# A change to a kernel

A Trainium2 kernel in raw Bass. Each change is traced through the code before it is run; then its result is given, and at the end why.

## The inputs

The reference program's inputs, by name, type and shape:

~~~text
x: float32 [8, 128, 512]
ctx_4096: float32 [8, 128, 512]
fside_Bx32xSxS2_0: float32 [8, 32, 128, 128]
mask_BxSxS2_bk0: bool [8, 128, 128]
L0_attn_up_w: float32 [128, 512]
L0_attn_gate_w: float32 [128, 512]
L0_attn_local_point: float32 [128]
L0_attn_local_approx_output: float32 [512, 128]
L0_attn_fuse_weight: float32 [512, 128, 6]
L0_attn_discount_factor: float32 [6]
L0_attn_ffn_gate_w: float32 [1248, 512]
L0_attn_ffn_up_w: float32 [1248, 512]
L0_attn_ffn_down_w: float32 [512, 1248]
L0_xattn_Wq: float32 [512, 4096]
L0_xattn_Wk: float32 [512, 4096]
L0_xattn_Wv: float32 [512, 4096]
L0_xattn_Wo: float32 [4096, 512]
L0_ffn_W_org: float32 [512, 512]
L0_ffn_lora_down: float32 [8, 512, 64]
L0_ffn_lora_up: float32 [8, 64, 512]
L0_ffn_lora_keys: float32 [8, 128]
L0_ffn_Wq: float32 [128, 512]
L1_attn_qkv_w: float32 [12288, 512]
L1_attn_out_w: float32 [512, 4096]
L1_attn_gate_w: float32 [4096, 512]
L1_attn_norm_w: float32 [4096]
L1_xattn_Wq: float32 [512, 512]
L1_xattn_Wk: float32 [512, 128]
L1_xattn_Wv: float32 [512, 128]
L1_xattn_Wo: float32 [512, 512]
L1_ffn_weight_q3: int8 [8192, 12]
L1_ffn_weight_norm: float32 [8192, 1]
L1_ffn_bias: float32 [512]
~~~

## The kernel

This version passes the check below. Parts that the changes do not touch are left out, as marked.

~~~python
import numpy as np
import concourse.bass as bass
from concourse import mybir
from contextlib import ExitStack
FP32 = mybir.dt.float32
F32R = mybir.dt.float32r
I32 = mybir.dt.int32
U8 = mybir.dt.uint8
ACT = mybir.ActivationFunctionType
ALU = mybir.AluOpType
AX = mybir.AxisListType
P = 128
B, S, D = 8, 128, 512
T = B * S
KC = D // P
HALF = T // 2
HB = B // 2
NSLOT, PIECE = 5, 1024
TAYLOR = 7
FG = 5
FPAD = FG * 256
HG = 16
E, R = 8, 64
KVH, GQ, HD = 8, 4, 16
EPS = 1e-5
MASKED = 1e30
PJ_PER = dict(ln=B, taylor=4, ffn=FG * 8, l0x=HG * 16, l0f=8, l1a=HG * 20, l1xv=4, l1x=4 * KC, l1f=4)
PJ_ORDER = ["ln0", "taylor", "ffn", "ln1", "l0x", "ln2", "l0f", "ln3", "l1a", "ln4", "l1xv", "l1x", "l1f", "ln5"]
# ... lines 29 to 33 left out
L0X_STEPS = [("T", 0), ("F", 0), ("V", 0), ("T", 1), ("F", 1), ("O", 0), ("V", 1), ("T", 2), ("F", 2), ("O", 1),
             ("V", 2), ("T", 3), ("F", 3), ("O", 2), ("V", 3), ("F", 4), ("S", 0), ("O", 3), ("F", 5), ("F", 6),
             ("F", 7)]
L1A_STEPS = [("F", 0), ("V", 0), ("F", 1), ("O", 0), ("V", 1), ("F", 2), ("O", 1), ("V", 2), ("F", 3), ("O", 2),
             ("V", 3), ("F", 4), ("O", 3), ("F", 5), ("S", 0), ("F", 6), ("F", 7), ("F", 8), ("F", 9)]
def halves(engine, groups, half):
    last = groups - 1
# ... lines 41 to 50 left out
    pair(B // 2 - 1, False, True)
def starts(order, per):
    at, out = 0, {}
    for name in order:
        out[name] = at
# ... lines 56 to 62 stand in the diff
TP = dict(l0x=0, l1x=HG * B)
SLOT = dict(
    taylor=[0] * 5,
    ffn=[1, 1, 1],
    l0x=[1 + FG, 1 + FG, 1 + FG, 1],
    l0f=[1 + FG + HG, 1 + FG + HG, 1 + FG + HG, 1 + HG, 1],
    l0f_up=2 + FG + HG,
    l1a=[3 + FG + HG, 2 + FG + HG, 2 + FG + HG, 2 + HG, 2],
    l1x=[3 + FG + 2 * HG, 2 + FG + 2 * HG, 2 + FG + 2 * HG, 2 + 2 * HG, 2 + HG],
    l1x_o=[3 + FG + 2 * HG, 3 + 2 * HG],
)
def build(nc, a):
    ctx = ExitStack()
    with ctx:
        def sb(name, shape, dt=FP32):
            return ctx.enter_context(nc.sbuf_tensor(name, shape, dt))
        def psum(name):
            return ctx.enter_context(nc.psum_tensor(name, [P, 512], FP32))
        def sem(name):
            return ctx.enter_context(nc.semaphore(name))
        RAW = sb("raw", [P, NSLOT, PIECE])
        WH = sb("w_hi", [P, NSLOT, PIECE], F32R)
        WL = sb("w_lo", [P, NSLOT, PIECE], F32R)
        X = sb("x", [P, B, D])
        XTH = sb("xt_hi", [P, KC, T], F32R)
        XTL = sb("xt_lo", [P, KC, T], F32R)
        with ExitStack() as shared:
            Y = shared.enter_context(nc.sbuf_tensor("y", [P, B, D], FP32))
            SQ = shared.enter_context(nc.sbuf_tensor("sumsq", [P, B, 256], FP32))
            G = shared.enter_context(nc.sbuf_tensor("gate", [P, 2, 512], FP32))
            F = shared.enter_context(nc.sbuf_tensor("silu", [P, 2, 512], FP32))
# ... lines 94 to 99 stand in the diff
            FS = shared.enter_context(nc.sbuf_tensor("side", [P, 2, HB, 2, S], FP32))
        KXH = sb("keys_hi", [P, 2, 512], F32R)
        KXL = sb("keys_lo", [P, 2, 512], F32R)
        with ExitStack() as shared:
            M = shared.enter_context(nc.sbuf_tensor("mask_bias", [P, B, S], FP32))
            MI = shared.enter_context(nc.sbuf_tensor("mask_int", [P, B, S // 4], I32))
            QI = shared.enter_context(nc.sbuf_tensor("q3_int", [P, 4, 64, 3], I32))
        VP = sb("values_padded", [P, 2, PIECE], F32R)
        PR = sb("probs", [P, 2, 512])
# ... lines 109 to 123 left out
        CE = sb("coef_exp", [P, 6])
# ... lines 125 to 147 left out
        pj = [psum("pj0"), psum("pj1")]
        sc = [psum("sc0"), psum("sc1")]
        tp = psum("tp")
        pv = psum("pv")
        ou = [psum("ou0"), psum("ou1")]
        consts_in, x_in, fs_in, mask_in = sem("consts_in"), sem("x_in"), [sem("fs_in0"), sem("fs_in1")], sem("mask_in")
        dt_in, out_done = sem("dt_in"), sem("out_done")
        w_in = [sem(f"w_in{s}") for s in range(NSLOT)]
        ta_used = sem("ta_used")
        w_hi = [sem(f"w_hi{s}") for s in range(NSLOT)]
        w_ready = [sem(f"w_ready{s}") for s in range(NSLOT)]
        dve_gate = sem("dve_gate")
        c_in, c_hi, c_ready = [sem("c_in0"), sem("c_in1")], sem("c_hi"), sem("c_ready")
        passed = sem("passed")
        ln_stat, ln_aggr, ln_var, ln_std, ln_rstd, ln_x = (sem(n) for n in
            ("ln_stat", "ln_aggr", "ln_var", "ln_std", "ln_rstd", "ln_x"))
        pj_full, pj_hi, pj_done = sem("pj_full"), sem("pj_hi"), sem("pj_done")
        ou_full, x_done = sem("ou_full"), sem("x_done")
        sc_full, sc_done = sem("sc_full"), sem("sc_done")
        tp_full, pt_hi, tp_done = sem("tp_full"), sem("pt_hi"), sem("tp_done")
        pv_full, ct_hi, pv_done = sem("pv_full"), sem("ct_hi"), sem("pv_done")
        ce_ready, ta_d, ta_k, ta_t, ta_hi, ta_lo = (sem(n) for n in
            ("ce_ready", "ta_d", "ta_k", "ta_t", "ta_hi", "ta_lo"))
        ff_sg, ff_hi, ff_lo = (sem(n) for n in ("ff_sg", "ff_hi", "ff_lo"))
        m_ready, fm_ready = sem("m_ready"), [sem("fm_ready0"), sem("fm_ready1")]
# ... lines 173 to 181 stand in the diff
            ("kr_full", "kr_hi", "kr_lo", "kx_ready", "lx_max", "lx_nm", "lx_exp", "lx_rc", "lx_on"))
        dq, w_deq, bias_added = sem("dq"), sem("w_deq"), sem("bias_added")
        def f32(ap):
            return ap.bitcast(FP32)
        def wslot(t, s, cols):
# ... lines 187 to 198 stand in the diff
            return t[:, m * 512:(m + 1) * 512]
        def q1(t, c):
            return t[:, c * 256:(c + 1) * 256]
        V1 = 1024
        PT1 = V1 + B * P
# ... lines 204 to 207 left out
        TY = [FSF[:, n * 512:(n + 1) * 512] for n in range(4)]
# ... lines 209 to 212 left out
        SG = PR[:, 0, :]
        def part(t, j):
            return t[:, j // 2, (j % 2) * 256:(j % 2 + 1) * 256]
        def score(j):
            return sc[j // 2][:, (j % 2) * 256:(j % 2 + 1) * 256]
        def turned_probs(j):
            return tp[:, (j % 2) * 256:(j % 2 + 1) * 256]
        def nth(base, i, per, j):
            return i * per + (base + j), (base + j) % 2
# ... lines 222 to 226 left out
        def _(sp):
# ... lines 228 to 238 left out
            for dst, name in zip(CONSTS, CONSTS_IN):
                sp.dma_start(dst, a[name]).then_inc(consts_in, 16)
# ... lines 241 to 264 left out
            with sp.Fori(0, HG) as i:
                for s in range(NSLOT):
                    load(s, i + SLOT["l1a"][s], a["l1a_w"][bass.ds(i, 1), s].rearrange("a p n -> (a p) n"))
                sp.wait_ge(sc_done, i * B + 2 + SC["l1a"])
# ... lines 269 to 271 left out
            sp.wait_ge(la_gflo, HG * B)
# ... lines 273 to 276 left out
            for b in range(B):
                sp.wait_ge(x_done, OU["l1f"] + b + 1)
# ... lines 279 to 281 left out
        def _(pool):
            def hold(*waits):
                for s, v in waits:
                    pool.wait_ge(s, v)
                pool.sem_inc(passed, 1)
            def split(s, k, free=None):
                pool.wait_ge(w_in[s], k * 16 + 16)
                hold(*([free] if free else []))
                pool.tensor_tensor(WH[:, s, :], RAW[:, s, :], ONE[:].broadcast_to((P, PIECE)), ALU.mult).then_inc(w_hi[s], 1)
                pool.wait_ge(w_hi[s], k + 1)
                pool.tensor_tensor(WL[:, s, :], RAW[:, s, :], f32(WH[:, s, :]), ALU.subtract).then_inc(w_ready[s], 1)
            def split_ctx(n):
                for c in range(KC):
                    src = FSF[:, (c % 2) * T:(c % 2 + 1) * T]
                    pool.wait_ge(c_in[c % 2], 16 * (2 * n + c // 2 + 1))
                    pool.tensor_tensor(CH[:, c, :], src, ONE[:].broadcast_to((P, T)), ALU.mult).then_inc(c_hi, 1)
                    pool.wait_ge(c_hi, KC * n + c + 1)
                    pool.tensor_tensor(CL[:, c, :], src, f32(CH[:, c, :]), ALU.subtract).then_inc(c_ready, 1)
# ... lines 300 to 325 left out
            pool.memset(Y[:], 0.0).then_inc(y_zero, 1)
            pool.memset(SQ[:], 0.0).then_inc(y_zero, 1)
# ... lines 328 to 345 left out
            def pair(i, first, last):
                def pad_values(bb):
                    hold((pv_full, i * 16 + (PV["l1x"] + 8 * bb - 8)))
                    for t, pad in zip((AH, AL), PADS[bb % 2]):
                        src = f32(t[:, bass.ds(i * 256 + (V1 + bb * P), P)]).rearrange("p (k w) -> p k w", w=HD)
                        pool.tensor_tensor(pad.rearrange("p (k w) -> p k w", w=P)[:, :, 0:HD], src,
                                           ONE[:].unsqueeze(2).broadcast_to((P, KVH, HD)), ALU.mult).then_inc(pad_ready, 1)
                def block_keys(n, part):
# ... lines 354 to 357 left out
                    pool.tensor_tensor(kx[:, n % 2, :].rearrange("p (j s) -> p j s", j=GQ),
                                       keys.unsqueeze(1).broadcast_to((P, GQ, S)),
                                       BM[:].unsqueeze(2).broadcast_to((P, GQ, S)), ALU.mult).then_inc(kx_ready, 1)
# ... lines 361 to 365 left out
                for m in range(16):
                    hold((lx_rc, i * 16 + (m + 1)))
                    p = PR[:, m % 2, :].rearrange("p (h s) -> p h s", h=GQ)
                    pool.tensor_tensor(p, p, RC[:, m % 2 * GQ:(m % 2 + 1) * GQ].unsqueeze(2).broadcast_to((P, GQ, S)),
                                       ALU.mult).then_inc(lx_pn, 1)
# ... lines 371 to 378 left out
        def _(pe):
            def mm3(out, w, x, first=True, last=True):
                (wh, wl), (xh, xl) = w, x
                pe.matmul(out, wh, xh, start=first, stop=False)
                pe.matmul(out, wh, xl, start=False, stop=False)
                return pe.matmul(out, wl, xh, start=False, stop=last)
            def pj_free(n):
                if not isinstance(n, int) or n >= 2:
                    pe.wait_ge(pj_done, n - 1)
# ... lines 388 to 390 left out
            def layer_norm(l):
                for b in range(B):
# ... lines 393 to 397 left out
                    last.then_inc(pj_full, 1)
            def project(fill, w, x, width=512):
# ... lines 400 to 403 left out
                last.then_inc(pj_full, 1)
            def both(ts, f):
                return tuple(f(t) for t in ts)
            XT, C, W, A = (XTH, XTL), (CH, CL), (WH, WL), (AH, AL)
# ... lines 408 to 461 left out
            def l0x_half(now, before):
                for kind, n in L0X_STEPS:
                    if kind in "FS" and now:
                        i, hf = now
                    elif kind in "TVO" and before:
# ... lines 467 to 470 left out
                    if kind == "F" and n < 4:
                        s, x = ((0, XT), (1, C))[n // 2]
                        if hf == 0 and n % 2 == 0:
                            ready(s, i + SLOT["l0x"][s])
                        project(nth(PJ["l0x"], i, 16, hf * 8 + n), wcols(s, n % 2), wide(x, hf))
                    elif kind == "F":
                        if hf == 0 and n == 4:
                            ready(2, i + SLOT["l0x"][2])
                        project(nth(PJ["l0x"], i, 16, hf * 8 + n), rows(C, hf * HB + n - 4), wcols(2, 0, 256, 256), 256)
                    elif kind == "S":
                        pe.wait_ge(pj_done, i * 16 + (PJ["l0x"] + hf * 8 + 4))
# ... lines 482 to 490 stand in the diff
                        pe.wait_ge(tp_done, t + 2)
                        for h in range(2):
                            last = pe.transpose(turned_probs(n)[:, h * S:(h + 1) * S],
                                                part(PR, n)[:, h * S:(h + 1) * S], IDN[:])
                        last.then_inc(tp_full, 1)
                    elif kind == "V":
                        if n == 0:
                            pe.wait_ge(pj_done, i * 16 + (PJ["l0x"] + hf * 8 + 8))
# ... lines 499 to 507 stand in the diff
                        if hf == 0 and n == 0:
                            ready(3, i + SLOT["l0x"][3])
                        pe.wait_ge(pv_done, t + 2)
                        ou_free(m)
                        for h in range(2):
                            last = mm3(ou[bank][:], both(A, lambda t: tile_b(t)[:, h * S:(h + 1) * S]),
# ... lines 514 to 519 left out
            for b in range(B):
                n, bank = nth(OU["l0f"], 0, 0, b)
                pe.wait_ge(pj_done, PJ["ln2"] + b + 1)
                ou_free(n)
                for c in range(KC):
                    last = mm3(ou[bank][:], rows(XT, b)(c), wrows(0)(c), c == 0, c == KC - 1)
# ... lines 526 to 540 left out
            for hf in range(2):
# ... lines 542 to 547 left out
                for b in range(HB):
                    n, bank = nth(OU["l0f"], 0, 0, B + hf * HB + b)
                    ou_free(n)
                    for e in range(KC):
                        s = 4 if e < 2 else 0
                        last = mm3(ou[bank][:], both(A, lambda t: grp(t, e)[:, b * S:(b + 1) * S]),
# ... lines 554 to 556 left out
            def l1a_half(now, before):
                for kind, n in L1A_STEPS:
                    if kind in "FS" and now:
                        i, hf = now
                    elif kind in "VO" and before:
# ... lines 562 to 565 left out
                    if kind == "F" and n < 6:
                        s = (0, 1, 3)[n // 2]
                        if hf == 0 and n % 2 == 0:
                            ready(s, i + SLOT["l1a"][s])
                        project(nth(PJ["l1a"], i, 20, hf * 10 + n), wcols(s, n % 2), wide(XT, hf))
                    elif kind == "F":
                        if hf == 0 and n == 6:
# ... lines 573 to 595 stand in the diff
                        if hf == 0 and n == 0:
                            ready(4, i + SLOT["l1a"][4])
                        pe.wait_ge(la_gflo, t + 1)
                        ou_free(m)
                        for h in range(2):
                            last = mm3(ou[bank][:], both(A, lambda t: tile_b(t)[:, h * S:(h + 1) * S]),
# ... lines 602 to 604 left out
            pe.wait_ge(la_sqa, HG * B + 2)
# ... lines 606 to 610 left out
            ready(4, SLOT["l1x"][4])
            pe.wait_ge(c_ready, 2 * KC)
            for hf in range(2):
                project(nth(PJ["l1xv"], 0, 0, hf), wcols(4, 0), wide(C, hf))
            for s in (2, 3):
                ready(s, SLOT["l1x"][s])
            pe.wait_ge(sc_done, 2 + SC["l1x"])
            pe.wait_ge(x_done, OU["l1x"])
            for hf in range(2):
                if hf:
                    for f in range(2):
# ... lines 622 to 625 left out
                        last.then_inc(pj_full, 1)
# ... lines 627 to 635 left out
            def pair(i, first, last):
# ... lines 637 to 640 left out
                def scores(m):
                    bb, c, u = m // 8 % 2, m // 2 % 4, m % 2
                    n, bank = nth(SC["l1x"], i, 16, m)
                    if m % 16 in (0, 2, 4, 6):
                        pe.wait_ge(pj_done, i * KC + (PJ["l1x"] + m // 16 * KC + c + 1))
# ... lines 646 to 649 left out
                    mm3(sc[bank][:], both(A, lambda t: q1(t, c)[r, bb * S:(bb + 1) * S]),
                        both((KXH, KXL), lambda t: t[r, (m // 2) % 2, :])).then_inc(sc_full, 1)
                def transposes(m):
                    n, bank = nth(TP["l1x"], i, 16, m)
                    pe.wait_ge(lx_pn, i * 16 + (m + 1))
                    pe.wait_ge(tp_done, n + 2)
# ... lines 656 to 658 left out
                def values(m):
# ... lines 660 to 666 left out
                    pe.wait_ge(tp_done, n + 3)
                    mm3(out[:], tuple(t[:, 112 * k:112 * k + P] for t in PADS[bb % 2]),
                        both(A, lambda t: t[:, PT1 + bank * 512:PT1 + (bank + 1) * 512]),
                        k == 0, k == 7).then_inc(pv_full, 1)
                def output(bb):
                    pe.wait_ge(on_done, i * 2 + (2 + bb))
                    pe.wait_ge(x_done, i * 2 + (OU["l1x"] + bb))
# ... lines 674 to 701 left out
            for c in range(KC):
# ... lines 703 to 706 left out
                last.then_inc(pj_full, 1)
            layer_norm(5)
            for b in range(B):
                n, bank = nth(OU["l1f"], 0, 0, b)
                pe.wait_ge(pj_done, PJ["ln5"] + b + 1)
# ... lines 712 to 716 left out
        def _(act):
            def hi(fill, dst, src, scale=1.0):
                act.wait_ge(pj_full, fill[0] + 1)
                act.activation(dst, src, ACT.Copy, scale=scale).then_inc(pj_hi, 1)
# ... lines 721 to 726 left out
            act.sem_inc(lx_exp, 2)
            act.sem_inc(la_sq, 1)
            act.wait_ge(consts_in, 16 * len(CONSTS))
            act.activation(CE[:], DC[:], ACT.Exp, scale=-1.0).then_inc(ce_ready, 1)
            layer_norm(0)
            for hf in range(2):
                for m in range(TAYLOR):
# ... lines 734 to 736 left out
                    act.activation(grp(AH, m), TY[3 * (m % 2)], ACT.Copy,
                                   scale=CE[:, m - 1:m] if m else 1.0).then_inc(ta_hi, 1)
            def ffn_half(now, before):
                for kind, f in FFN_STEPS:
                    if kind == "F" and now:
# ... lines 742 to 744 left out
                        if f % 2 == 0:
                            act.wait_ge(pj_full, n + 1)
                            act.wait_ge(pj_done, n)
                            act.activation(SG, pj[bank][:], ACT.Sigmoid).then_inc(ff_sg, 1)
                        else:
                            act.wait_ge(pj_done, n + 1)
                            if j == 0:
                                act.wait_ge(ou_full, i * B + (OU["ffn"] + hf * HB - HB))
# ... lines 753 to 758 stand in the diff
                        i, hf = now
                    elif kind in "TV" and before:
                        i, hf = before
                        t = i * B + (hf * HB + n)
                    else:
                        continue
                    def exps(j):
                        act.wait_ge(sx_nm, i * B + (hf * HB + j + 9))
                        for h in range(2):
                            p = part(PR, j)[:, h * S:(h + 1) * S]
                            last = act.activation(p, p, ACT.Exp, bias=NM[:, j, h:h + 1], accum_out=SU[:, j, h:h + 1])
                        last.then_inc(sx_exp, 1)
# ... lines 771 to 780 stand in the diff
                        exps(0)
# ... lines 782 to 788 stand in the diff
                        act.activation(tile_b(AH), pv[:, 0:256], ACT.Copy).then_inc(ct_hi, 1)
            halves(act, HG, l0x_half)
            layer_norm(2)
            act.wait_ge(lf_v, 3)
            act.activation(LS[:], sc[1][0:B, 0:E], ACT.Exp, bias=LSM[:, 1:2], scale=P ** -0.5,
                           accum_out=LSM[:, 2:3]).then_inc(lf_a, 1)
            for hf in range(2):
                if hf:
                    act.wait_ge(ou_full, OU["l0f"] + B + HB)
                for e in range(KC):
                    n, bank = nth(PJ["l0f"], 0, 0, hf * 4 + e)
                    act.wait_ge(pj_done, n + 1)
                    act.activation(grp(AH, e), TY[bank], ACT.Copy).then_inc(lf_hi, 1)
# ... lines 802 to 817 stand in the diff
                    elif kind == "V" and before:
                        i, hf = before
                        t = i * B + (hf * HB + n)
                    else:
                        continue
                    if kind == "F":
                        m, bank = nth(PJ["l1a"], i, 20, hf * 10 + n)
                        act.wait_ge(pj_full, m + 1)
                        if n in (4, 5):
                            act.wait_ge(pv_done, i * B + (PV["l1a"] + hf * HB + 1))
# ... lines 828 to 844 stand in the diff
                        act.activation(SQT[bank], pv[:, 0:256], ACT.Square).then_inc(la_sq, 1)
# ... lines 846 to 853 stand in the diff
            layer_norm(4)
            for hf in range(2):
                if hf:
                    for f in range(2):
                        fill = nth(PJ["l1xv"], 0, 0, 2 + f)
                        hi(fill, AH[:, V1 + f * HALF:V1 + (f + 1) * HALF], pj[fill[1]][:])
                act.wait_ge(kr_full, hf + 1)
                for m, bank in enumerate(key_banks[hf]):
                    act.activation(CH[:, m, hf * HALF:(hf + 1) * HALF], bank[:], ACT.Copy).then_inc(kr_hi, 1)
            for s in range(2, 4):
                act.wait_ge(w_in[s], (SLOT["l1x_o"][s - 2] + 1) * 16)
                act.activation(WH[:, s, :], RAW[:, s, :], ACT.Copy).then_inc(w_hi[s], 1)
            def pair(i, first, last):
                def queries(f):
                    fill = nth(PJ["l1x"], i, KC, f)
                    hi(fill, q1(AH, f % KC), pj[fill[1]][:, 0:256])
                def exps(m):
                    n, bank = nth(0, i, 16, m)
                    act.wait_ge(lx_nm, n + 1)
                    for h in range(GQ):
                        at = bank * GQ + h
# ... lines 875 to 878 left out
                def heads(bb):
                    act.wait_ge(pv_full, i * 16 + (PV["l1x"] + 8 * bb + 8))
                    act.wait_ge(ou_full, i * 2 + (OU["l1x"] + bb))
                    act.activation(AH[:, ON1:ON1 + 512], (pv, ou[1])[bb % 2][:], ACT.Copy).then_inc(lx_on, 1)
# ... lines 883 to 886 left out
                for m in range(16):
# ... lines 888 to 895 left out
                    act.wait_ge(pv_full, i * 16 + (PV["l1x"] + m - 1))
                    act.activation(AH[:, PT1 + bank * 512:PT1 + (bank + 1) * 512], tp[:], ACT.Copy).then_inc(pt_hi, 1)
# ... lines 898 to 904 left out
            for c in range(KC):
                fill = nth(PJ["l1f"], 0, 0, c)
# ... lines 907 to 909 left out
        def _(dve):
            def lo(fill, hi_at, dst, src, hi_part, scale=None):
                dve.wait_ge(pj_hi, hi_at + 1)
                if scale is None:
                    dve.tensor_tensor(dst, src, f32(hi_part), ALU.subtract).then_inc(pj_done, 1)
                else:
                    dve.scalar_tensor_tensor(dst, src, scale, f32(hi_part), ALU.mult, ALU.subtract).then_inc(pj_done, 1)
            def add_output(n, bank, dst):
                dve.wait_ge(ou_full, n + 1)
                dve.tensor_tensor(dst, dst, ou[bank][:], ALU.add).then_inc(x_done, 1)
# ... lines 920 to 925 left out
            def layer_norm(l):
                if l == 4:
                    dve.wait_ge(la_y, B)
                elif l:
                    dve.wait_ge(x_done, OU[{1: "l0x", 2: "l0f", 3: "l1a", 5: "l1f"}[l]])
# ... lines 931 to 942 left out
                def turned(b):
                    n, bank = nth(PJ[f"ln{l}"], 0, 0, b)
                    at = (slice(None), slice(None), slice(b * S, (b + 1) * S))
                    lo((n, bank), HI[f"ln{l}"] + b, XTL[at], pj[bank][:].rearrange("p (c s) -> p c s", c=KC), XTH[at])
                for b in range(B):
                    if b >= 2:
                        dve.wait_ge(pj_full, PJ[f"ln{l}"] + b - 1)
                    dve.tensor_scalar(PR[:, b % 2, :], X[:, b, :], MV[:, b, 0:1], RS[:, b:b + 1],
                                      ALU.subtract, ALU.mult).then_inc(ln_x, 1)
# ... lines 952 to 955 left out
            def dequantise():
# ... lines 957 to 966 left out
                dve.wait_ge(w_ready[0], SLOT["l1x"][0] + 1)
                dve.wait_ge(w_ready[1], SLOT["l1x"][1] + 1)
# ... lines 969 to 981 left out
                step(dve.tensor_scalar(wf, wf, 1.0 / 7.0, None, ALU.mult))
                step(dve.tensor_tensor(wg, wg, QN2[:].unsqueeze(2).broadcast_to((P, 64, 32)), ALU.mult))
                dve.tensor_tensor(wg, wg, norm.unsqueeze(2).broadcast_to((P, 64, 32)), ALU.subtract).then_inc(w_deq, 1)
            dve.sem_inc(sc_done, 2)
# ... lines 986 to 992 stand in the diff
            dve.wait_ge(ce_ready, 1)
            layer_norm(0)
            def taylor_outputs(hf):
                for b in range(HB):
# ... lines 997 to 999 left out
            for hf in range(2):
                up, delta, keep = TY[0], TY[1], TY[2]
                n0, bank0 = nth(PJ["taylor"], 0, 0, 2 * hf)
                dve.wait_ge(pj_full, n0 + 1)
                if hf:
                    dve.wait_ge(ta_lo, TAYLOR)
                dve.tensor_copy(up, pj[bank0][:]).then_inc(ta_t, 1)
                dve.wait_ge(pj_full, n0 + 2)
                dve.wait_ge(ta_t, hf * TAYLOR + 1)
                dve.tensor_scalar(delta, pj[1 - bank0][:], LP[:], None, ALU.subtract).then_inc(ta_d, 1)
                dve.wait_ge(ta_d, hf + 1)
                dve.tensor_scalar(keep, delta, -2.5, None, ALU.is_ge).then_inc(pj_done, 1)
                dve.wait_ge(pj_done, n0 + 1)
                dve.scalar_tensor_tensor(keep, delta, 2.5, keep, ALU.is_le, ALU.mult).then_inc(pj_done, 1)
                if hf:
                    taylor_outputs(0)
                for m in range(TAYLOR):
                    if m + 1 < TAYLOR:
                        src, dst = TY[3 * (m % 2)], TY[3 * ((m + 1) % 2)]
# ... lines 1019 to 1021 left out
                        if m + 1 == 5:
                            dve.tensor_tensor(dst, src, delta, ALU.mult).then_inc(ta_k, 1)
                            dve.wait_ge(ta_k, hf + 1)
                            dve.tensor_tensor(dst, dst, keep, ALU.mult).then_inc(ta_t, 1)
                        else:
                            dve.tensor_tensor(dst, src, delta, ALU.mult).then_inc(ta_t, 1)
                    dve.wait_ge(ta_hi, hf * TAYLOR + m + 1)
                    if m:
                        dve.scalar_tensor_tensor(grp(AL, m), TY[3 * (m % 2)], CE[:, m - 1:m], f32(grp(AH, m)),
                                                 ALU.mult, ALU.subtract).then_inc(ta_lo, 1)
                    else:
                        dve.tensor_tensor(grp(AL, m), TY[0], f32(grp(AH, m)), ALU.subtract).then_inc(ta_lo, 1)
                if hf:
                    taylor_outputs(1)
            def ffn_half(now, before):
                def chunk_lo(i, hf, j):
                    dve.wait_ge(ff_hi, i * 4 + (2 * hf + j + 1))
                    g = 2 * hf + j
                    dve.tensor_tensor(grp(AL, g), HF[j], f32(grp(AH, g)), ALU.subtract).then_inc(ff_lo, 1)
                for kind, f in FFN_STEPS:
                    if kind == "F" and now:
# ... lines 1043 to 1045 left out
                        if f % 2 == 0:
                            dve.wait_ge(ff_sg, i * 4 + (2 * hf + j + 1))
                            dve.wait_ge(pj_done, n)
                            dve.tensor_tensor(HF[j], pj[bank][:], SG, ALU.mult).then_inc(pj_done, 1)
                            if j:
                                chunk_lo(i, hf, 0)
                        else:
                            dve.wait_ge(pj_full, n + 1)
                            dve.wait_ge(pj_done, n)
                            dve.tensor_tensor(HF[j], HF[j], pj[bank][:], ALU.mult).then_inc(pj_done, 1)
# ... lines 1056 to 1065 left out
            dve.tensor_scalar(MF, MI[:].bitcast(U8).rearrange("p b s -> p (b s)"), -1.0, MASKED,
                              ALU.add, ALU.mult).then_inc(m_ready, 1)
            layer_norm(1)
            def l0x_half(now, before):
                def biased_max(i, hf, j):
# ... lines 1071 to 1073 left out
                    dve.sem_inc(dve_gate, 1)
# ... lines 1075 to 1079 left out
                    last.then_inc(sc_done, 1)
                    dve.wait_ge(sc_done, t + 3)
                    dve.tensor_scalar(NM[:, j, 0:2], MX[:, j, 0:2], -1.0, MASKED / 10,
                                      ALU.mult, ALU.min).then_inc(sx_nm, 1)
                def normalise(i, hf, j):
# ... lines 1085 to 1090 left out
                    p = part(PR, j).rearrange("p (h s) -> p h s", h=2)
                    dve.tensor_tensor(p, p, RC[:, 0:2].unsqueeze(2).broadcast_to((P, 2, S)), ALU.mult).then_inc(sx_pn, 1)
                for kind, n in L0X_STEPS:
                    if kind in "FS" and now:
                        i, hf = now
                    elif kind in "TVO" and before:
                        i, hf = before
                        t = i * B + (hf * HB + n)
# ... lines 1099 to 1111 stand in the diff
                        biased_max(i, hf, 0)
# ... lines 1113 to 1120 stand in the diff
                        dve.wait_ge(ct_hi, t + 1)
                        dve.tensor_tensor(tile_b(AL), pv[:, 0:256], f32(tile_b(AH)), ALU.subtract).then_inc(pv_done, 1)
                    else:
# ... lines 1124 to 1129 stand in the diff
                dve.tensor_reduce(dst[:].rearrange("p c b -> p (c b)"),
                                  f32(t[:]).rearrange("p c (b s) -> p (c b) s", b=B), axis=AX.X, op=ALU.add).then_inc(lf_sum, 1)
            dve.wait_ge(lf_sum, 2)
            dve.tensor_tensor(XM3[:], XM[:], XM2[:], ALU.add).then_inc(lf_sum, 1)
            for b in range(B):
# ... lines 1135 to 1137 left out
            dve.tensor_scalar(LQT[:], sc[0][:, 0:B], 1.0 / S, None, ALU.mult).then_inc(lf_v, 1)
# ... lines 1139 to 1141 left out
            dve.tensor_scalar(LSM[:, 1:2], LSM[:, 0:1], -P ** -0.5, None, ALU.mult).then_inc(lf_v, 1)
# ... lines 1143 to 1145 left out
            dve.tensor_scalar(LCO[:], LS[:], LSM[:, 3:4], None, ALU.mult).then_inc(lf_v, 1)
# ... lines 1147 to 1151 left out
            for hf in range(2):
                for e in range(KC):
                    n, bank = nth(PJ["l0f"], 0, 0, hf * 4 + e)
                    dve.wait_ge(pj_full, n + 1)
                    dve.tensor_tensor(TY[bank].rearrange("p (b s) -> p b s", b=HB),
                                      pj[bank][:].rearrange("p (b s) -> p b s", b=HB),
                                      LCR[:, e, hf * HB:(hf + 1) * HB].unsqueeze(2).broadcast_to((P, HB, S)),
                                      ALU.mult).then_inc(pj_done, 1)
                    dve.wait_ge(lf_hi, hf * 4 + e + 1)
                    dve.tensor_tensor(grp(AL, e), TY[bank], f32(grp(AH, e)), ALU.subtract).then_inc(lf_lo, 1)
                for b in range(HB):
                    n, bank = nth(OU["l0f"], 0, 0, B + hf * HB + b)
                    add_last(n, bank, hf * HB + b)
# ... lines 1165 to 1186 stand in the diff
                    elif kind in "VO" and before:
                        i, hf = before
                        t = i * B + (hf * HB + n)
                    else:
                        continue
                    if kind == "F":
                        m, bank = nth(PJ["l1a"], i, 20, hf * 10 + n)
                        dve.wait_ge(la_sg, m + (1 - PJ["l1a"]))
                        if n in (4, 5):
                            g = G[:, n - 4, :]
# ... lines 1197 to 1212 stand in the diff
                    elif kind == "V":
                        bank, b = n % 2, hf * HB + n
                        dve.wait_ge(la_sq, t + 2)
                        dve.tensor_tensor(GT[bank].rearrange("p (h s) -> p h s", h=2),
                                          pv[:, 0:256].rearrange("p (h s) -> p h s", h=2),
                                          G[:, :, n * S:(n + 1) * S], ALU.mult).then_inc(pv_done, 1)
# ... lines 1219 to 1226 stand in the diff
            halves(dve, HG, l1a_half)
            dve.wait_ge(la_ss, 1)
            dve.tensor_scalar(SS[:], tp[:, 0:B], 1.0 / (2 * HG * P), EPS, ALU.mult, ALU.add).then_inc(la_v, 1)
            dve.wait_ge(la_a, 1)
            dve.reciprocal(YR[:], SSD[:]).then_inc(la_v, 1)
            dve.wait_ge(la_v, 2)
            for b in range(B):
                dve.scalar_tensor_tensor(X[:, b, :], Y[:, b, :], YR[:, b:b + 1], X[:, b, :],
                                         ALU.mult, ALU.add).then_inc(la_y, 1)
            layer_norm(4)
            for hf in range(2):
                n, bank = nth(PJ["l1xv"], 0, 0, hf)
                dve.wait_ge(pj_full, n + 1)
                dve.tensor_copy(TY[hf], pj[bank][:]).then_inc(pj_done, 1)
            dequantise()
            for hf in range(2):
                if hf:
                    for f in range(2):
                        fill = nth(PJ["l1xv"], 0, 0, 2 + f)
                        at = slice(V1 + f * HALF, V1 + (f + 1) * HALF)
                        lo(fill, HI["l1xv"] + f, AL[:, at], pj[fill[1]][:], AH[:, at])
                at = slice(hf * HALF, (hf + 1) * HALF)
                for m, bank in enumerate(key_banks[hf]):
                    dve.wait_ge(kr_hi, hf * KC + m + 1)
                    dve.tensor_tensor(CL[:, m, at], bank[:], f32(CH[:, m, at]), ALU.subtract).then_inc(kr_lo, 1)
            for s in range(2, 4):
                dve.wait_ge(w_hi[s], SLOT["l1x_o"][s - 2] + 1)
                dve.tensor_tensor(WL[:, s, :], RAW[:, s, :], f32(WH[:, s, :]), ALU.subtract).then_inc(w_ready[s], 1)
            def pair(i, first, last):
                def queries(f):
                    fill = nth(PJ["l1x"], i, KC, f)
                    lo(fill, i * KC + (HI["l1x"] + f), q1(AL, f % KC), pj[fill[1]][:, 0:256], q1(AH, f % KC))
                def row_max(m):
                    n, bank = nth(SC["l1x"], i, 16, m)
# ... lines 1261 to 1263 left out
                    dve.wait_ge(lx_max, i * 16 + (m + 1))
                    dve.tensor_scalar(NM[:, bank, :], MX[:, bank, :], -HD ** -0.5, None, ALU.mult).then_inc(lx_nm, 1)
                def row_recip(m):
                    dve.wait_ge(lx_exp, i * 16 + (m + 3))
# ... lines 1268 to 1274 stand in the diff
                def heads(bb):
                    dve.wait_ge(lx_on, i * 2 + (bb + 1))
                    at = slice(ON1, ON1 + 512)
                    dve.tensor_tensor(AL[:, at], (pv, ou[1])[bb % 2][:], f32(AH[:, at]), ALU.subtract).then_inc(on_done, 1)
                def add(bb):
                    n = i * 2 + (OU["l1x"] + bb)
# ... lines 1281 to 1311 left out
            for c in range(KC):
                fill = nth(PJ["l1f"], 0, 0, c)
# ... lines 1314 to 1325 left out
def kernel(**inputs):
# ... lines 1327 to 1336 left out
    for dst, src in zip(fp, (g[L0 + "ffn_gate_w"], g[L0 + "ffn_up_w"], g[L0 + "ffn_down_w"].T)):
# ... lines 1338 to 1346 left out
    l0x = np.stack([in_cols(g[X0 + n].T) for n in ("Wq", "Wk", "Wv")] + [out_rows(g[X0 + "Wo"])], 1)
# ... lines 1348 to 1352 left out
    l1a = np.stack([in_cols(qkv[n]) for n in range(3)] + [in_cols(g[L1 + "gate_w"]), out_rows(g[L1 + "out_w"].T)], 1)
# ... lines 1354 to 1358 left out
    l1x = np.concatenate([square(g[X1 + "Wq"]), square(wk), blocks(wv).reshape(1, P, PIECE), square(wo)])
# ... lines 1360 to 1388 left out
~~~

## The check

Each version is built for the chip and then run in the instruction-level simulator with its race detector on. The run must end, and the outputs must be finite and agree with the reference within bounds. A version can fail by a data race, a semaphore race, a deadlock, NaN or inf, wrong values, a read of memory that it has not written, or a refusal by the build. The simulator fills memory that was never written with NaN and refuses most reads of bytes that still belong to an earlier tile.

## Change 1, to the kernel above

~~~diff
--- before.py
+++ after.py
@@ -56,7 +56,7 @@
         at += per["ln" if name[:2] == "ln" else name]
     return out
 PJ = starts(PJ_ORDER, PJ_PER)
-HI = starts(PJ_ORDER, {k: v if k in ("ln", "l0x", "l1x", "l1f") else 2 if k == "l1xv" else 0 for k, v in PJ_PER.items()})
+HI = starts(PJ_ORDER, {k: v if k in ("ln", "l1x", "l1f") else 2 if k == "l1xv" else 0 for k, v in PJ_PER.items()})
 OU = starts(OU_ORDER, OU_PER)
 SC = dict(l0x=0, l1a=HG * B, l1x=2 * HG * B)
 PV = dict(l0x=0, l1a=HG * B, l1x=2 * HG * B)
@@ -94,6 +94,10 @@
         CH = sb("ctx_hi", [P, KC, T], F32R)
         CL = sb("ctx_lo", [P, KC, T], F32R)
         NA = 3840
+        with ExitStack() as shared:
+            QK = shared.enter_context(nc.sbuf_tensor("queries_keys", [P, 4, 512], FP32))
+            VT = shared.enter_context(nc.sbuf_tensor("values", [P, HB, 256], FP32))
+            TA = shared.enter_context(nc.sbuf_tensor("probs_turned", [P, 2, 256], FP32))
         AH = sb("act_hi", [P, NA], F32R)
         AL = sb("act_lo", [P, NA], F32R)
         with ExitStack() as shared:
@@ -173,9 +177,8 @@
         sx_nm, sx_exp, sx_sm, sx_rc, sx_pn = (sem(n) for n in ("sx_nm", "sx_exp", "sx_sm", "sx_rc", "sx_pn"))
         lf_sum, lf_pe, lf_v, lf_a, lf_hi, lf_lo = (sem(n) for n in
             ("lf_sum", "lf_pe", "lf_v", "lf_a", "lf_hi", "lf_lo"))
-        y_zero, la_sg, la_hi, la_lo, la_sdhi, la_sdlo, la_sq, la_sqa, la_gfhi, la_gflo = (
-            sem(n) for n in ("y_zero", "la_sg", "la_hi", "la_lo", "la_sdhi", "la_sdlo", "la_sq",
-                             "la_sqa", "la_gfhi", "la_gflo"))
+        y_zero, la_sg, la_sq, la_sqa, la_gfhi, la_gflo = (
+            sem(n) for n in ("y_zero", "la_sg", "la_sq", "la_sqa", "la_gfhi", "la_gflo"))
         la_ss, la_v, la_a, la_y = sem("la_ss"), sem("la_v"), sem("la_a"), sem("la_y")
         pads_zero, pad_ready, on_done, lx_pn = (sem(n) for n in ("pads_zero", "pad_ready", "on_done", "lx_pn"))
         kr_full, kr_hi, kr_lo, kx_ready, lx_max, lx_nm, lx_exp, lx_rc, lx_on = (sem(n) for n in
@@ -187,12 +190,8 @@
             return t[:, s, :].rearrange("p (c n) -> p c n", n=cols)
         def wpair(t, s, cols):
             return t[:, s:s + 2, :].rearrange("p s (c n) -> p (s c) n", n=cols)
-        def qk(t, which, h):
-            return t[:, (2 * which + h) * 512:(2 * which + h + 1) * 512]
-        def vt(t, j):
-            return t[:, 2048 + j * 256:2048 + (j + 1) * 256]
-        def tile_a(t, n=0):
-            return t[:, 3072 + n * 256:3328 + n * 256]
+        def heads_of(which, h, j):
+            return QK[:, 2 * which + h, j * S:(j + 1) * S]
         def tile_b(t):
             return t[:, 3584:3840]
         def grp(t, m):
@@ -482,9 +481,8 @@
                         pe.wait_ge(sc_done, i * B + (hf * HB + 2))
                         for j in range(HB):
                             for h in range(2):
-                                last = mm3(score(j)[:, h * S:(h + 1) * S],
-                                           both(A, lambda t: qk(t, 0, h)[:, j * S:(j + 1) * S]),
-                                           both(A, lambda t: qk(t, 1, h)[:, j * S:(j + 1) * S]))
+                                last = pe.matmul(score(j)[:, h * S:(h + 1) * S], heads_of(0, h, j), heads_of(1, h, j),
+                                                 start=True, stop=True)
                             last.then_inc(sc_full, 1)
                     elif kind == "T":
                         pe.wait_ge(sx_pn, t + 1)
@@ -499,9 +497,8 @@
                         pe.wait_ge(tp_done, t + 3)
                         pe.wait_ge(pv_done, t + 1)
                         for h in range(2):
-                            last = mm3(pv[:, h * S:(h + 1) * S],
-                                       both(A, lambda t: vt(t, n)[:, h * S:(h + 1) * S]),
-                                       both(A, lambda t: tile_a(t)[:, h * S:(h + 1) * S]))
+                            last = pe.matmul(pv[:, h * S:(h + 1) * S], VT[:, n, h * S:(h + 1) * S],
+                                             TA[:, n % 2, h * S:(h + 1) * S], start=True, stop=True)
                         last.then_inc(pv_full, 1)
                     else:
                         m, bank = nth(OU["l0x"], i, B, hf * HB + n)
@@ -573,23 +570,21 @@
                             ready(2, i + SLOT["l1a"][2])
                         project(nth(PJ["l1a"], i, 20, hf * 10 + n), rows(XT, hf * HB + n - 6), wcols(2, 0, 256, 256), 256)
                     elif kind == "S":
-                        pe.wait_ge(la_lo, i * 16 + (hf * 8 + 6))
+                        pe.wait_ge(pj_done, i * 20 + (PJ["l1a"] + hf * 10 + 4))
                         pe.wait_ge(sc_done, i * B + (SC["l1a"] + hf * HB + 2))
                         for j in range(HB):
                             for h in range(2):
-                                last = mm3(score(j)[:, h * S:(h + 1) * S],
-                                           both(A, lambda t: qk(t, 1, h)[:, j * S:(j + 1) * S]),
-                                           both(A, lambda t: qk(t, 0, h)[:, j * S:(j + 1) * S]))
+                                last = pe.matmul(score(j)[:, h * S:(h + 1) * S], heads_of(1, h, j), heads_of(0, h, j),
+                                                 start=True, stop=True)
                             last.then_inc(sc_full, 1)
                     elif kind == "V":
                         if n == 0:
-                            pe.wait_ge(la_lo, i * 16 + (hf * 8 + 10))
-                        pe.wait_ge(la_sdlo, t + 1)
+                            pe.wait_ge(pj_done, i * 20 + (PJ["l1a"] + hf * 10 + 10))
+                        pe.wait_ge(sc_done, t + (SC["l1a"] + 3))
                         pe.wait_ge(pv_done, t + (PV["l1a"] + 1))
                         for h in range(2):
-                            last = mm3(pv[:, h * S:(h + 1) * S],
-                                       both(A, lambda t: vt(t, n)[:, h * S:(h + 1) * S]),
-                                       both(A, lambda t: tile_a(t, n % 2)[:, h * S:(h + 1) * S]))
+                            last = pe.matmul(pv[:, h * S:(h + 1) * S], VT[:, n, h * S:(h + 1) * S],
+                                             part(PR, n)[:, h * S:(h + 1) * S], start=True, stop=True)
                         last.then_inc(pv_full, 1)
                     else:
                         m, bank = nth(OU["l1a"], i, B, hf * HB + n)
@@ -753,6 +748,7 @@
                             act.activation(grp(AH, 2 * hf + j), HF[j], ACT.Copy).then_inc(ff_hi, 1)
             halves(act, FG, ffn_half)
             layer_norm(1)
+            act.wait_ge(pj_done, PJ["l0x"])
             def l0x_half(now, before):
                 for kind, n in L0X_STEPS:
                     if kind in "FS" and now:
@@ -771,10 +767,11 @@
                     if kind == "F":
                         fill = nth(PJ["l0x"], i, 16, hf * 8 + n)
                         bank = pj[fill[1]]
+                        act.wait_ge(pj_full, fill[0] + 1)
                         if n < 4:
-                            hi(fill, qk(AH, n // 2, n % 2), bank[:], S ** -0.5 if n < 2 else 1.0)
+                            act.activation(QK[:, n, :], bank[:], ACT.Copy, scale=S ** -0.5 if n < 2 else 1.0).then_inc(pj_done, 1)
                         else:
-                            hi(fill, vt(AH, n - 4), bank[:, 0:256])
+                            act.activation(VT[:, n - 4, :], bank[:, 0:256], ACT.Copy).then_inc(pj_done, 1)
                         if n in (6, 7):
                             exps(n - 4)
                     elif kind == "S":
@@ -782,7 +779,7 @@
                         exps(1)
                     elif kind == "T":
                         act.wait_ge(tp_full, t + 1)
-                        act.activation(tile_a(AH), turned_probs(n), ACT.Copy).then_inc(pt_hi, 1)
+                        act.activation(TA[:, n % 2, :], turned_probs(n), ACT.Copy).then_inc(tp_done, 1)
                     else:
                         act.wait_ge(pv_full, t + 1)
                         act.wait_ge(ou_full, t + OU["l0x"])
@@ -802,16 +799,6 @@
             layer_norm(3)
             act.wait_ge(y_zero, 2)
             def l1a_half(now, before):
-                def tile_hi(i, hf, j):
-                    t = i * B + (hf * HB + j)
-                    act.wait_ge(sc_done, t + (SC["l1a"] + 3))
-                    act.wait_ge(pv_full, t + (PV["l1a"] - 1))
-                    act.activation(tile_a(AH, j % 2), part(PR, j), ACT.Copy).then_inc(la_sdhi, 1)
-                def fill_hi(i, hf, f):
-                    x = f if f < 4 else f - 2
-                    act.wait_ge(pj_done, i * 20 + (PJ["l1a"] + hf * 10 + f + 1))
-                    dst = qk(AH, f // 2, f % 2) if f < 4 else vt(AH, f - 6)
-                    act.activation(dst, F[:, x % 2, 0:dst.shape[1]], ACT.Copy).then_inc(la_hi, 1)
                 for kind, n in L1A_STEPS:
                     if kind in "FS" and now:
                         i, hf = now
@@ -828,17 +815,9 @@
                             act.activation(G[:, n - 4, :], pj[bank][:], ACT.Sigmoid).then_inc(la_sg, 1)
                         else:
                             x = n if n < 4 else n - 2
-                            act.wait_ge(la_lo, i * 16 + (hf * 8 + x + 1))
                             w = 512 if n < 4 else 256
                             act.activation(F[:, x % 2, 0:w], pj[bank][:, 0:w], ACT.Sigmoid).then_inc(la_sg, 1)
-                        if n not in (0, 5, 6):
-                            fill_hi(i, hf, n - 1)
-                        if n == 9:
-                            fill_hi(i, hf, 9)
-                    elif kind == "S":
-                        tile_hi(i, hf, 0)
-                        tile_hi(i, hf, 1)
-                    else:
+                    elif kind == "V":
                         bank = n % 2
                         act.wait_ge(pv_full, t + (PV["l1a"] + 1))
                         act.wait_ge(la_sqa, t + 1)
@@ -846,8 +825,6 @@
                         act.wait_ge(pv_done, t + (PV["l1a"] + 2))
                         act.wait_ge(ou_full, t + OU["l1a"])
                         act.activation(tile_b(AH), GT[bank], ACT.Copy).then_inc(la_gfhi, 1)
-                        if n < 2:
-                            tile_hi(i, hf, n + 2)
             halves(act, HG, l1a_half)
             act.wait_ge(la_v, 1)
             act.activation(SSD[:], SS[:], ACT.Sqrt).then_inc(la_a, 1)
@@ -986,7 +963,6 @@
             dve.sem_inc(tp_done, 2)
             dve.sem_inc(pv_done, 1)
             dve.sem_inc(sx_nm, B)
-            dve.sem_inc(la_lo, 2)
             dve.sem_inc(la_sqa, 2)
             dve.sem_inc(on_done, 1)
             dve.wait_ge(x_in, 32)
@@ -1099,13 +1075,6 @@
                     else:
                         continue
                     if kind == "F":
-                        fill = nth(PJ["l0x"], i, 16, hf * 8 + n)
-                        at = i * 16 + (HI["l0x"] + hf * 8 + n)
-                        bank = pj[fill[1]]
-                        if n < 4:
-                            lo(fill, at, qk(AL, n // 2, n % 2), bank[:], qk(AH, n // 2, n % 2), S ** -0.5 if n < 2 else None)
-                        else:
-                            lo(fill, at, vt(AL, n - 4), bank[:, 0:256], vt(AH, n - 4))
                         if n in (5, 6):
                             biased_max(i, hf, n - 3)
                     elif kind == "S":
@@ -1113,8 +1082,6 @@
                         biased_max(i, hf, 1)
                         normalise(i, hf, 0)
                     elif kind == "T":
-                        dve.wait_ge(pt_hi, t + 1)
-                        dve.tensor_tensor(tile_a(AL), turned_probs(n), f32(tile_a(AH)), ALU.subtract).then_inc(tp_done, 1)
                         if n + 1 < HB:
                             normalise(i, hf, n + 1)
                     elif kind == "V":
@@ -1124,6 +1091,7 @@
                         m, bank = nth(OU["l0x"], i, B, hf * HB + n)
                         (add_last if isinstance(i, int) and i == HG - 1 else add_output_b)(m, bank, hf * HB + n)
             halves(dve, HG, l0x_half)
+            dve.wait_ge(pj_done, PJ["ln2"])
             layer_norm(2)
             dve.wait_ge(pj_done, PJ["ln2"] + B)
             for dst, t in ((XM, XTH), (XM2, XTL)):
@@ -1165,22 +1133,12 @@
             layer_norm(3)
             dve.wait_ge(y_zero, 2)
             def l1a_half(now, before):
-                def fill_lo(i, hf, f):
-                    x = f if f < 4 else f - 2
-                    at = (lambda t: qk(t, f // 2, f % 2)) if f < 4 else (lambda t: vt(t, f - 6))
-                    dve.wait_ge(la_hi, i * 16 + (hf * 8 + x + 1))
-                    dve.tensor_tensor(at(AL), F[:, x % 2, 0:at(AL).shape[1]], f32(at(AH)), ALU.subtract).then_inc(la_lo, 1)
                 def decayed(i, hf, j):
                     t = i * B + (hf * HB + j)
                     if hf == 0 and j == 0:
                         dve.wait_ge(dt_in, i * 16 + 16)
                     dve.wait_ge(sc_full, i * B + (SC["l1a"] + hf * HB + 2 * (j // 2) + 2))
                     dve.tensor_tensor(part(PR, j), score(j), DT[:], ALU.mult).then_inc(sc_done, 1)
-                def tile_lo(i, hf, j):
-                    t = i * B + (hf * HB + j)
-                    dve.wait_ge(la_sdhi, t + 1)
-                    dve.tensor_tensor(tile_a(AL, j % 2), part(PR, j), f32(tile_a(AH, j % 2)),
-                                      ALU.subtract).then_inc(la_sdlo, 1)
                 for kind, n in L1A_STEPS:
                     if kind in "FS" and now:
                         i, hf = now
@@ -1197,16 +1155,11 @@
                             dve.tensor_scalar(g, g, NW[:, bass.ds(i * 2 + (n - 4), 1)], None, ALU.mult).then_inc(pj_done, 1)
                         else:
                             x = n if n < 4 else n - 2
-                            w = 512 if n < 4 else 256
-                            dve.tensor_tensor(F[:, x % 2, 0:w], F[:, x % 2, 0:w], pj[bank][:, 0:w],
-                                              ALU.mult).then_inc(pj_done, 1)
-                        if n not in (0, 5, 6):
-                            fill_lo(i, hf, n - 1)
+                            dst = QK[:, n, :] if n < 4 else VT[:, n - 6, :]
+                            w = dst.shape[1]
+                            dve.tensor_tensor(dst, F[:, x % 2, 0:w], pj[bank][:, 0:w], ALU.mult).then_inc(pj_done, 1)
                         if n in (6, 7):
-                            tile_lo(i, hf, n - 6)
                             decayed(i, hf, n - 4)
-                        if n == 9:
-                            fill_lo(i, hf, 9)
                     elif kind == "S":
                         decayed(i, hf, 0)
                         decayed(i, hf, 1)
@@ -1219,8 +1172,6 @@
                         dve.tensor_tensor(SQ[:, b, :], SQ[:, b, :], SQT[bank], ALU.add).then_inc(la_sqa, 1)
                         dve.wait_ge(la_gfhi, t + 1)
                         dve.tensor_tensor(tile_b(AL), GT[bank], f32(tile_b(AH)), ALU.subtract).then_inc(la_gflo, 1)
-                        if n < 2:
-                            tile_lo(i, hf, n + 2)
                     else:
                         m, bank = nth(OU["l1a"], i, B, hf * HB + n)
                         add_output(m, bank, Y[:, hf * HB + n, :])
@@ -1268,7 +1219,7 @@
                     at = slice(m % 2 * GQ, (m % 2 + 1) * GQ)
                     dve.reciprocal(RC[:, at], SUMS[:, at]).then_inc(lx_rc, 1)
                 def turned_lo(m):
-                    n, bank = nth(TP["l1x"], i, 16, m)
+                    n, bank = nth(0, i, 16, m)
                     dve.wait_ge(pt_hi, n + 1)
                     at = slice(PT1 + bank * 512, PT1 + (bank + 1) * 512)
                     dve.tensor_tensor(AL[:, at], tp[:], f32(AH[:, at]), ALU.subtract).then_inc(tp_done, 1)
~~~

### Trace

1. The diff, hunk by hunk.
 - `HI`: l0x drops to 0 fills on `pj_hi`.
 - New scoped `QK` [P,4,512], `VT` [P,4,256] and `TA` [P,2,256], FP32, placed before `AH`.
 - Semaphores `la_hi`, `la_lo`, `la_sdhi`, `la_sdlo` go.
 - `qk`, `vt`, `tile_a` go; `heads_of` arrives.
 - PE l0x S and V: one fp32 matmul replaces each `mm3`.
 - PE l1a S and V: likewise, waiting on `pj_done` and `sc_done`, with `PR` as moving operand.
 - ACT l0x: a wait at `PJ["l0x"]`; fills and turned tiles are written once and increment `pj_done` and `tp_done`.
 - ACT l1a: `tile_hi`, `fill_hi` and the `la_lo` wait go.
 - DVE: the `la_lo` seed goes; l0x low parts go; a wait at `PJ["ln2"]` arrives; l1a products go straight to `QK`/`VT`; `fill_lo` and `tile_lo` go.
 - `turned_lo`: the base becomes 0.

2. Space and aliasing. The `shared` scope closes before `AH` is allocated, so the three tensors share bytes with `AH`, as `Y`, `SQ` and others are placed. Sizes are 8192 + 4096 + 2048 = 14336 B against `AH` at 3840*4 = 15360 B. `tile_b` starts at column 3584, byte 14336, exactly where `TA` ends. If the allocation reuses the released bytes, `AH`'s tile_b is untouched and no total grows.

3. Operands. `heads_of` gives [128,128] fp32 from SBUF for both sides; `VT`, `TA` and `PR` slices also match at 128 by 128. Outputs are 128 fp32 columns in one bank. Two `start=True` matmuls share a bank: the Trainium skill's PSUM page says `first_mm` clears bits, not data, and each group here is a single matmul, so the first half's result stays.

4. Does `pj_done` now have two engines incrementing out of order? DVE increments through ln1. ACT has `act.wait_ge(pj_done, PJ["l0x"])` before its first increment. l0x has 16 groups of 16, 256 increments, all ACT. DVE then waits for `PJ["ln2"]`, which is `PJ["l0x"]` + 256, before its first ln2 increment. Both handovers are ordered by a full count.

5. `pj_hi` and `pt_hi` counts. l0x no longer calls `hi`, and `HI["ln2"]` = `HI["ln1"]` + 8 agrees. `pt_hi` now counts only l1x: i=0, m=0 waits for 1, and i=1, m=15 waits for 32. The bank was (128+m)%2 and is m%2, the same. Users of `pt_hi` in left-out lines cannot be checked.

6. `tp_done`. DVE seeds 2. PE T at t=0 waits 2, then ACT waits `tp_full` 1, writes `TA[0]` and makes 3; V at t=0 waits t+3 = 3. For t=127, V waits 130, and the first l1x transpose also waits n+2 = 130. DVE's l1x increments depend on that transpose, so no wait mixes the ACT and DVE increments. At T1 PE waits 3, so it never writes the `tp` bank while ACT reads tile 0.

7. Can ACT overwrite `TA[0]` at T2 before V0 has read it? The PE list puts V0 ahead of T1 and T2, and ACT waits T2's `tp_full`. The skill's TensorE page says matmuls start and complete in program order, so V0's reads are over. At a half boundary, V2 precedes the next T0.

8. `QK` and `VT` reuse in l0x. S waits `pj_done` base + hf*8 + 4: F0 to F3 are complete. The next half's F0 is issued after S, so ACT's `pj_full` wait covers S's reads. V0 waits +8, all fills of its half. V3 stands before the next F4, so `VT[0]` is free when F4's fill is full. The last group, i=15, follows the same list.

9. Can l0x deadlock? ACT F4 comes before `exps(0)`, so PE F6, needing fill F4, is released. `exps(0)` needs `biased_max(0)`, which needs PE's S, which needs ACT's F3. ACT's F6 copy then runs `exps(2)`, served by DVE's F5 step, which now waits on nothing of F5. No cycle appears in the printed waits.

10. The removed DVE wait on `pt_hi` at T also implied that the prior normalisation was complete. Can `normalise(2)` overwrite `RC` while `normalise(1)` still reads it? The reciprocal follows the earlier multiply on one engine, and the skill calls VectorE a strict FIFO; its stated same-engine danger is read-after-write. The waits inside `normalise` are left out, but its own reads are not altered. `PR` parts differ by j, and `sx_pn` still orders PE. A slight doubt remains only about how a same-engine overwrite is judged.

11. l1a's `F` buffer loses its `la_lo` guard. Who holds ACT from overwriting `F[x%2]` before DVE multiplies fill x-2? PE's fill m waits `pj_done` m-1, which covers fill m-2, and ACT waits `pj_full` m+1. n=2 follows n=0 (m-2). n=6 (x=4) follows n=2 (x=2), m-4. The next half's n=0 follows n=8 (x=6), m-2. Every trip is covered.

12. l1a waits. 10 fills per half give 20 per group. S waits +4, and F0 to F3 have written `QK`. V0 waits +10. V at t waits `sc_done` SC+t+3, being seed 2 plus t+1 `decayed` calls; j=2 and 3 are made at F6 and F7, before the next half's V. For overwrites, `decayed(0)` of the next half waits that half's S on `sc_full`, and all V reads of `PR` precede S. DVE's `QK[0]` write waits `la_sg`, hence the F0 fill, hence the previous S. `VT[0]` at F6 comes after V3.

13. `AH` bytes change writer. ACT wrote them in l0x and l0f (`grp(AH, e)`, columns 0 to 2047). DVE waited `lf_hi` for those, and `pj_done` at `PJ["ln2"]` for `VT`. PE's l0f reads precede the l1a fills. After l1a, ACT writes `AH` again only behind layer norm 4, which follows `la_y` and PE's finished work. ln4's `PR` writes follow `la_ss`, after PE's last V.

14. Values. l0x keeps `S ** -0.5` on n<2; slot n equals the old 2*which+h; l1a keeps keys stationary. fp32 operands replace the three-term split, so the sums are the same quantities.

15. Forecast: no fault stands. The riskiest new access is ACT's write of `F[:, x % 2]` without `la_lo`, closed by `pe.wait_ge(pj_done, n - 1)` ahead of each fill. Left-out users of `pt_hi` and the overwrite of `RC` carry the remaining doubt. The version should pass.

Verdict before the run: it passes the check (chance of passing: 86 in 100).

### Result

The version passed the check. It also gave the right result on a Trainium2 chip.

## Why change 1 passed

A near version failed with a semaphore race:

~~~text
SemaphoreRace: Activation (I-5528) increments semaphore 137:pj_done from 60 to 61 and is not ordered after PE (I-1757)'s wait for it >= 60, which can be met by DVE (I-7157) (incremented it to 60) and also by this update: on hardware the wait may pass after either.
~~~

From that version to this one:

~~~diff
--- before.py
+++ after.py
@@ -749,4 +749,5 @@
             halves(act, FG, ffn_half)
             layer_norm(1)
+            act.wait_ge(pj_done, PJ["l0x"])
             def l0x_half(now, before):
                 for kind, n in L0X_STEPS:
@@ -1091,4 +1092,5 @@
                         (add_last if isinstance(i, int) and i == HG - 1 else add_output_b)(m, bank, hf * HB + n)
             halves(dve, HG, l0x_half)
+            dve.wait_ge(pj_done, PJ["ln2"])
             layer_norm(2)
             dve.wait_ge(pj_done, PJ["ln2"] + B)
~~~

`pj_done` changes hands. DVE increments it through ln1, ACT makes all of l0x's increments, and DVE resumes at ln2. From the code, `PJ["l0x"]` is 8 + 4 + 40 + 8 = 60.

Without `act.wait_ge(pj_done, PJ["l0x"])`, ACT's first l0x copy needs only `pj_full` at 61. PE may issue that fill once `pj_done` reaches 59. ACT could therefore increment before DVE's 60th. The near version's message names this: ACT's step from 60 to 61 is not ordered after PE's wait for 60, which DVE's increment can also meet.

That PE wait is likely `pe.wait_ge(pj_done, n - 1)` for fill 61. The fill goes to `pj[1]`, which also held fill 59, ln1's last, so an early pass could overwrite what DVE still reads (not run).

With the wait, ACT adds nothing until DVE's 60 are in. The rule behind the message: an increment that a wait does not count but that could also help to meet it must be ordered after that wait or after the increments that the wait counts.

`dve.wait_ge(pj_done, PJ["ln2"])` does the same for the return to DVE at 60 + 256 = 316. The near version lacks both lines and its message names only the first handover, so removing this one alone is not run.

The trace in hindsight. Step 4 decided it: it asked whether two engines can increment `pj_done` out of order and closed both handovers with the two added waits and the 256 ACT increments. It gave no value for `PJ["l0x"]`, which is 60. Step 15 ranked the `F` buffer as riskiest, while the near run puts the sharpest risk at the first handover.

The result settles the doubt of step 10 about overwriting `RC` and that of step 5 about other users of `pt_hi`, as far as the check and that chip run reach. Step 10 rested on left-out lines in `normalise`, and steps 11 and 15 on `project` calling `pj_free`, which is also left out. Step 2 assumed that released bytes are reused.

To carry over. When a change moves a shared counter's increments from one engine to another for one phase, check at each handover that each of the new engine's increments is ordered after every wait that does not count it, or after the increments which that wait counts. Waiting for the old engine's full count before the new engine's first increment, as here, is one way to get this.
